# A change to a kernel

A Trainium2 kernel in raw Bass. Each change is traced through the code before it is run; then its result is given, and at the end why.

## The inputs

From the reference program:

~~~python
kernel_name = 'mk_vit_tower_cls_d2_tok_img1024_r4_d69e80'
~~~

The reference program's inputs, by name, type and shape:

~~~text
x: float32 [8, 512, 256, 4]
cls_tok: float32 [1, 1, 256]
L0_tok_weight: float32 [256, 4]
L0_tok_weighted_sum: float32 [256, 256]
L0_attn_sf_w: float32 [256, 256]
L0_attn_sf_b: float32 [256]
L0_attn_mask: float32 [256, 256]
L0_attn_wq: float32 [256, 256]
L0_attn_bq: float32 [256]
L0_attn_wk: float32 [256, 256]
L0_attn_bk: float32 [256]
L0_attn_wv: float32 [256, 256]
L0_attn_bv: float32 [256]
L0_attn_wo: float32 [256, 256]
L0_attn_bo: float32 [256]
L0_attn_ff1_w: float32 [1024, 256]
L0_attn_ff1_b: float32 [1024]
L0_attn_ff2_w: float32 [256, 1024]
L0_attn_ff2_b: float32 [256]
L0_attn_g1: float32 [256]
L0_attn_b1: float32 [256]
L0_attn_g2: float32 [256]
L0_attn_b2: float32 [256]
L0_attn_g3: float32 [256]
L0_attn_b3: float32 [256]
L0_ffn_w_gate: float32 [704, 256]
L0_ffn_w_up: float32 [704, 256]
L0_ffn_w_down: float32 [256, 704]
L1_attn_w_in: float32 [1024, 256]
L1_attn_b_in: float32 [1024]
L1_attn_w_conv: float32 [512, 1, 4]
L1_attn_b_conv: float32 [512]
L1_attn_w_xproj: float32 [32, 512]
L1_attn_w_dt: float32 [16, 512]
L1_attn_b_dt: float32 [16]
L1_attn_w_out: float32 [256, 512]
L1_ffn_W_qkv: float32 [256, 768]
L1_ffn_b_qkv: float32 [768]
L1_ffn_W_gate: float32 [256, 8]
L1_ffn_b_gate: float32 [8]
L1_ffn_W_experts: float32 [8, 256, 256]
L1_ffn_b_experts: float32 [8, 256]
~~~

## The kernel

This version passes the check below. Parts that the changes do not touch are left out, as marked.

~~~python
import concourse.bass as bass
from concourse import mybir
from contextlib import ExitStack
import numpy as np
FP32 = mybir.dt.float32
BF16 = mybir.dt.bfloat16
U32 = mybir.dt.uint32
ALU = mybir.AluOpType
ACT = mybir.ActivationFunctionType
AX = mybir.AxisListType.X
P = 128
B, S, D, DP1 = 8, 512, 256, 4
# ... lines 13 to 15 left out
I4 = 704
BLK = 16
DI, DS, DC = 2 * D, 16, 4
E = 8
TB = S // P
NT = 1 + B * TB
# ... lines 22 to 29 left out
def tiles(eng, peeled=3, tail=0):
    for s in range(peeled):
        yield s, s % 2, s // 2
    with eng.Fori(0, (NT - peeled - tail) // 2) as i:
        yield 2 * i + peeled, 1, i + peeled // 2
        yield 2 * i + peeled + 1, 0, i + peeled // 2 + 1
    for s in range(NT - tail, NT):
        yield s, s % 2, s // 2
def known(s):
    return s if isinstance(s, int) else 9
def past(eng, sem, value):
    if not isinstance(value, int) or value > 0:
        eng.wait_ge(sem, value)
class Chain:
    def __init__(self, eng, sem, base=0):
        self.eng, self.sem, self.base, self.n = eng, sem, base, 0
    def did(self, ins):
        ins.then_inc(self.sem, 1)
        self.n += 1
    def wait(self):
        self.eng.wait_ge(self.sem, self.base + self.n)
    def link(self, ins):
        self.did(ins)
        self.wait()
class Area:
    def __init__(self, nc, name):
        self.nc, self.name, self.ctx, self.used = nc, name, ExitStack(), []
        self.ctx.callback(self.clear)
    def sb(self, name, shape, dt=FP32):
        return self.ctx.enter_context(self.nc.sbuf_tensor(f"{self.name}_{name}", shape, dt))
    def sem(self, name):
        self.used.append(self.nc.alloc_semaphore(f"{self.name}_{name}"))
        return self.used[-1]
# ... lines 63 to 70 left out
def col(env, name, k=0):
    a, n = COLS[name]
    return env.cols[:, a + k:a + k + 1]
class Ahead:
    def __init__(self, region, sem):
        self.region, self.sem, self.at, self.loads = region, sem, 0, []
# ... lines 77 to 90 left out
    def row(self, src):
# ... lines 92 to 94 left out
    def rows(self, src):
# ... lines 96 to 99 left out
    def start(self, sp):
        for dst, src in self.loads:
            sp.dma_start(dst, src).then_inc(self.sem, 16)
    def wait(self, eng):
        eng.wait_ge(self.sem, 16 * len(self.loads))
def load_weight(sp, dst, src, sem):
    sp.dma_start(dst, src.rearrange("(k p) o -> p k o", p=P)).then_inc(sem, 16)
def pass_constants(nc, env, io):
    a = Area(nc, "const")
    with a.ctx:
# ... lines 110 to 113 left out
        def _(sp):
# ... lines 115 to 117 left out
            sp.dma_start(env.h[0:B, 0, :], io["cls_tok"][0].to_broadcast([B, D])).then_inc(s_in, 16)
# ... lines 119 to 126 left out
def pass_tokens(nc, env, io):
    a = Area(nc, "tok")
    KT = DP1 * KD
    ps = env.ps
    with a.ctx:
# ... lines 132 to 137 left out
        bias = a.sb("bias", [P, D])
# ... lines 139 to 143 left out
        mv = a.sb("mv", [P, 2, 2])
        rs = a.sb("rs", [P, 2, 2])
        t1 = a.sb("t1", [P, 4])
        s_w, s_fold, s_bias, s_wr, s_bc = (a.sem(n) for n in ("w", "fold", "bias", "wr", "bc"))
        s_xin = a.sems("xin", 4)
        s_tok0 = a.sem("tok0")
        s_tok, s_h, s_stat, s_rs, s_x0, s_x0b, s_z, s_T, s_zT, s_sf, s_x, c_dve, c_pool = (
            a.sem(n) for n in ("tok", "h", "stat", "rs", "x0", "x0b", "z", "T", "zT", "sf", "x", "c_dve", "c_pool"))
        block = a.block()
        @block.sync
        def _(sp):
            load_weight(sp, wsT[:, :, :], io["wsT"], s_w)
            sp.dma_start(wd[:, :, :], io["wdT"].rearrange("d o -> (d o)").rearrange("(a n) -> a n", a=1)
                         .to_broadcast([P, DP1 * D]).rearrange("p (d o) -> p d o", d=DP1)).then_inc(s_w, 16)
# ... lines 158 to 170 left out
        def _(pe):
# ... lines 172 to 176 left out
            def tok(s, u, n, part):
                if known(s) == 0:
                    return
                pe.wait_ge(s_xin[2 * part + u], 16 * n + 16 * u)
# ... lines 181 to 185 left out
                last.then_inc(s_tok if part else s_tok0, 1)
            def transposes(s, u):
                pe.wait_ge(s_z, s + 1)
# ... lines 189 to 193 left out
                last.then_inc(s_T, 1)
# ... lines 195 to 213 left out
        def _(act):
            def take_zT(s, u):
                act.wait_ge(s_T, s + 1)
# ... lines 217 to 220 left out
            nc.scalar.copy(bias[:, :], ps[:, 6, 0:D]).then_inc(s_bc, 1)
# ... lines 222 to 228 left out
        def _(pool):
            pool.wait_ge(s_bc, 1)
            for s, u, n in tiles(pool):
                ch = Chain(pool, c_pool, 5 * s)
                pool.wait_ge(s_stat, s + 1)
                if known(s) >= 2:
                    pool.wait_ge(s_z, s - 1)
# ... lines 236 to 238 left out
                ch.link(nc.gpsimd.tensor_tensor(t1[:, 1:2], rs[:, u, 0:1], rs[:, u, 0:1], ALU.mult))
                ch.link(nc.gpsimd.tensor_tensor(t1[:, 2:3], t1[:, 1:2], var, ALU.mult))
                ch.link(nc.gpsimd.tensor_tensor(t1[:, 3:4], t1[:, 2:3], env.eps[:, :], ALU.add))
                nc.gpsimd.tensor_tensor(rs[:, u, 1:2], t1[:, 3:4], env.mhalf[:, :], ALU.pow).then_inc(s_rs, 1)
                pool.wait_ge(s_x0, s + 1)
                nc.gpsimd.tensor_tensor(env.x[:, s, :], x0[:, u, :], bias[:, :], ALU.add).then_inc(s_x0b, 1)
        @block.vector
        def _(dve):
# ... lines 247 to 251 left out
            for k in range(KD):
                last = nc.vector.tensor_copy(b_rep[:, k, :], col(env, "b1", k).to_broadcast([P, P]))
# ... lines 254 to 261 left out
            for s, u, n in tiles(dve, 5):
                ch = Chain(dve, c_dve, s)
# ... lines 264 to 266 left out
                nc.vector.memset(env.gap[0:1, :], 0.0)
                nc.vector.bn_aggr(mv[:, u, :], st[:, :]).then_inc(s_stat, 1)
                dve.wait_ge(s_rs, s + 1)
                if known(s) >= 2:
                    dve.wait_ge(s_x0b, s - 1)
                    dve.wait_ge(s_T, s - 1)
                nc.vector.tensor_scalar(x0[:, u, :], env.h[:, s, :], mv[:, u, 0:1], rs[:, u, 0:1],
                                        ALU.subtract, ALU.mult).then_inc(s_x0, 1)
                dve.wait_ge(s_x0, s + 1)
                nc.vector.tensor_scalar(z[:, u, :], x0[:, u, :], rs[:, u, 1:2], None, ALU.mult).then_inc(s_z, 1)
# ... lines 277 to 280 left out
class Norm:
    def __init__(self, nc, env, a):
        self.nc, self.env = nc, env
        self.st = a.sb("st", [P, 2, 6])
        self.mv = a.sb("mv", [P, 2, 2])
        self.rs = a.sb("rs", [P, 2])
        self.ve = a.sb("ve", [P, 2])
        self.z = a.sb("z", [P, 2, D])
        self.s_stat, self.s_rs, self.s_z, self.c_dve, self.c_pool = (
            a.sem(n) for n in ("stat", "rs", "z", "c_ln", "c_rs"))
    def on_pool(self, pool, s, u):
        nc, env = self.nc, self.env
        pool.wait_ge(self.s_stat, s + 1)
        if known(s) >= 2:
            pool.wait_ge(self.s_z, s - 1)
        nc.gpsimd.tensor_tensor(self.ve[:, u:u + 1], self.mv[:, u, 1:2], env.eps[:, :], ALU.add).then_inc(self.c_pool, 1)
        pool.wait_ge(self.c_pool, s + 1)
        nc.gpsimd.tensor_tensor(self.rs[:, u:u + 1], self.ve[:, u:u + 1], env.mhalf[:, :], ALU.pow).then_inc(self.s_rs, 1)
    def stats(self, dve, src, s, u):
        nc, env = self.nc, self.env
        nc.vector.bn_stats(self.st[:, u, :], src).then_inc(self.c_dve, 1)
        dve.wait_ge(self.c_dve, s + 1)
        nc.vector.memset(env.gap[0:1, :], 0.0)
        nc.vector.bn_aggr(self.mv[:, u, :], self.st[:, u, :]).then_inc(self.s_stat, 1)
    def apply(self, dve, src, s, u, s_T):
        dve.wait_ge(self.s_rs, s + 1)
        if known(s) >= 2:
            dve.wait_ge(s_T, s - 1)
        self.nc.vector.tensor_scalar(self.z[:, u, :], src, self.mv[:, u, 0:1], self.rs[:, u:u + 1],
                                     ALU.subtract, ALU.mult).then_inc(self.s_z, 1)
QK_W = 4 * P
def pass_qkv(nc, env, io):
    a = Area(nc, "qkv")
    ps = env.ps
    with a.ctx:
# ... lines 316 to 324 left out
        ln = Norm(nc, env, a)
        s_rep, s_pb, s_bias, s_fold, s_kbd = (a.sem(n) for n in ("rep", "pb", "bias", "fold", "kbd"))
        s_T, s_zT, s_qk, s_v, s_qkf, s_p0, s_rest, s_p1, s_p2, s_va, s_c, s_cls = (
# ... lines 328 to 334 left out
        def _(sp):
# ... lines 336 to 339 left out
            for s, u, n in tiles(sp, 5):
# ... lines 341 to 354 left out
        def _(pe):
            pe.wait_ge(s_rep, 1)
            pre.wait(pe)
# ... lines 358 to 365 left out
            def transposes(s, u):
                pe.wait_ge(ln.s_z, s + 1)
                if known(s) >= 2:
                    pe.wait_ge(s_zT, s - 1)
                for k in range(KD):
                    last = nc.tensor.transpose(ps[:, u, k * P:(k + 1) * P], ln.z[:, u, k * P:(k + 1) * P],
                                               env.ident[:, :])
                last.then_inc(s_T, 1)
# ... lines 374 to 398 left out
            for s, u, n in tiles(pe, 5):
# ... lines 400 to 408 left out
        def _(act):
# ... lines 410 to 413 left out
            def take_zT(s, u):
                act.wait_ge(s_T, s + 1)
# ... lines 416 to 418 left out
            def take_qk(s, u, n):
# ... lines 420 to 426 left out
                for m in range(4):
                    last = nc.scalar.activation(qkf[:, u, m * P:(m + 1) * P], ps[:, 2 + u, m * P:(m + 1) * P],
                                                ACT.Identity, bias=bias_qk[:, m:m + 1])
# ... lines 430 to 435 left out
            def take_class(s, u, n):
# ... lines 437 to 439 left out
                nc.scalar.activation(cls_s[:, u, :], ps[0:NH, 6 + u, 0:P], ACT.Relu).then_inc(s_cls, 1)
            for s, u, n in tiles(act, 5):
# ... lines 442 to 450 left out
        def _(pool):
            def third(s, u):
                pool.wait_ge(s_p1, s + 1)
                nc.gpsimd.tensor_tensor(parts[:, u, 2, :], rest[:, u, :], parts[:, u, 1, :], ALU.subtract)\
                    .then_inc(s_p2, 1)
            for s, u, n in tiles(pool, 5):
                ln.on_pool(pool, s, u)
# ... lines 458 to 462 left out
        def _(dve):
            for k in range(KD):
                last = nc.vector.tensor_copy(b_rep[:, k, :], col(env, "b2", k).to_broadcast([P, P]))
# ... lines 466 to 479 left out
            def split(s, u):
                dve.wait_ge(s_p0, s + 1)
                past(dve, s_p2, s - 1)
                nc.vector.tensor_tensor(rest[:, u, :], qkf[:, u, :], parts[:, u, 0, :], ALU.subtract).then_inc(s_rest, 1)
                dve.wait_ge(s_rest, s + 1)
                nc.vector.tensor_copy(parts[:, u, 1, :], rest[:, u, :]).then_inc(s_p1, 1)
            def value(s, u, n):
# ... lines 487 to 497 left out
            ln.stats(dve, env.x[:, 0, :], 0, 0)
            for s, u, n in tiles(dve, 5, 2):
                ln.apply(dve, env.x[:, s, :], s, u, s_T)
                if known(s) < NT - 1:
                    ln.stats(dve, env.x[:, s + 1, :], s + 1, 1 - u)
                if known(s) >= 2:
# ... lines 504 to 506 left out
                    value(s - 2, u, n - 1)
            for s in (NT - 2, NT - 1):
                split(s, s % 2)
                value(s, s % 2, s // 2)
HG = 4
NG = NH // HG
HALF = NH // 2
PQ = (0, 0, 0, 1, 1, 2)
PK = (0, 1, 2, 0, 1, 0)
def load_half(sp, io, b, half, qs, ks, v, cls_w, sem):
    heads = slice(half * HALF, (half + 1) * HALF)
    for c in range(len(PQ)):
        for m, dst, part in ((half, qs, PQ[c]), (2 + half, ks, PK[c])):
            src = io["qk_parts"][part, m, :, bass.ds(1 + TB * b, TB), :].rearrange("(h d) n t -> d h (n t)", d=HD)
            sp.dma_start(dst[HD * c:HD * (c + 1), :, :], src).then_inc(sem, 16)
# ... lines 522 to 525 left out
def pass_causal(nc, env, io):
    a = Area(nc, "causal")
    ps = env.ps
    R = HD * len(PQ)
    with a.ctx:
        qs = a.sb("qs", [R, 2, HALF, S], BF16)
# ... lines 532 to 546 left out
        s_sc, s_relu, s_p = (a.sems(n, HG) for n in ("sc", "relu", "p"))
# ... lines 548 to 551 left out
        def _(sp):
# ... lines 553 to 556 left out
            for half in range(2):
                load_half(sp, io, 0, half, qs[:, half], ks[:, half], v[:, half], cls_w[:, half, :], s_load[half])
            env.ahead["mlp"].start(sp)
            with sp.Fori(1, B) as b:
                for half in range(2):
                    sp.wait_ge(s_pv, STEPS * (b - 1) + STEPS // 2 * (half + 1))
                    load_half(sp, io, b, half, qs[:, half], ks[:, half], v[:, half], cls_w[:, half, :], s_load[half])
        @block.tensor
        def _(pe):
# ... lines 566 to 573 left out
            def scores(b, g, kt):
                q = STEPS * b + TB * g + kt
                half, hh = g // 2, HG * (g % 2)
                if kt == 0 and g % 2 == 0:
                    pe.wait_ge(s_load[half], 16 * LOADS * (b + 1))
                for j in range(HG):
                    past(pe, s_p[j] if j % 2 else s_relu[j], q)
                    nc.tensor.matmul(ps[:, j, kt * P:S], ks[:, half, hh + j, kt * P:(kt + 1) * P],
                                     qs[:, half, hh + j, kt * P:S], start=True, stop=True).then_inc(s_sc[j], 1)
# ... lines 583 to 586 left out
            def values(b, g, kt):
                q = STEPS * b + TB * g + kt
                half, hh = g // 2, HG * (g % 2)
                bank = 4 + g % 2
                for j in range(HG):
                    pe.wait_ge(s_p[j], q + 1)
                    last = nc.tensor.matmul(ps[2 * HD * j:2 * HD * j + HD + 1, bank, kt * P:S],
                                            v[:, half, kt, (hh + j) * (HD + 1):(hh + j + 1) * (HD + 1)],
# ... lines 595 to 626 left out
        def _(act):
            def weigh(b, g, kt):
                q = STEPS * b + TB * g + kt
                for j in (0, 2):
                    act.wait_ge(s_sc[j], q + 1)
                    past(act, s_pv, q - 1)
                    nc.scalar.activation(w[:, j, kt % 2, 0:S - kt * P], ps[:, j, kt * P:S], ACT.Relu).then_inc(s_relu[j], 1)
# ... lines 634 to 661 left out
        def _(dve):
            ch = Chain(dve, c_dve)
# ... lines 664 to 670 left out
            ch.link(nc.vector.reciprocal(c8[:, 2, :], c8[:, 1, :]))
            ch.link(nc.vector.tensor_tensor(c8[:, 3, :], c8[:, 0, :], c8[:, 2, :], ALU.mult))
            dve.wait_ge(s_w, 64)
            nc.vector.tensor_tensor(env.o[0:B, 0, :].rearrange("p (h d) -> p h d", d=HD),
                                    v0[0:B, :].rearrange("p (h d) -> p h d", d=HD + 1)[:, :, 0:HD],
                                    c8[:, 3, :].rearrange("p (h a) -> p h a", a=1).to_broadcast([B, NH, HD]), ALU.mult)
# ... lines 677 to 687 left out
            def divide(b, g):
# ... lines 689 to 691 left out
                ch = Chain(dve, c_dve, 5 + 2 * n)
                ch.link(nc.vector.tensor_scalar(den[:, 0, :, :], sums[:, :, :, HD:HD + 1].rearrange("p t j d -> p t (j d)"),
                                                1e-9, None, ALU.add))
                ch.link(nc.vector.reciprocal(den[:, 1, :, :], den[:, 0, :, :]))
                for t in range(TB):
                    o = env.o[:, 1 + TB * b + t, HG * HD * g:HG * HD * (g + 1)].rearrange("p (j d) -> p j d", d=HD)
                    last = nc.vector.tensor_tensor(o, sums[:, t, :, 0:HD],
                                                   den[:, 1, t, :].rearrange("p (j a) -> p j a", a=1)
                                                   .to_broadcast([P, HG, HD]), ALU.mult)
# ... lines 701 to 714 left out
MAGIC = 1.5 * 2.0 ** 22
KI = 6
IP = KI * P
class Quantizer:
    def __init__(self, ch, x, val, spacing, small):
        def blocks(v):
            return v.rearrange("p (n k) -> p n k", k=BLK)
        nb = val.shape[-1] // BLK
        self.ch, self.val, self.spacing = ch, val, spacing
        self.x_blocks, self.val_blocks = blocks(x), blocks(val)
        self.top, self.sc, self.ri, self.r1 = (small[:, i, 0:nb] for i in range(4))
        self.each = [v.rearrange("p (n a) -> p n a", a=1).to_broadcast([P, nb, BLK]) for v in (self.ri, self.sc)]
def round_blocks(nc, rows, done):
    for q in rows:
        q.ch.did(nc.vector.tensor_reduce(q.top, q.x_blocks, AX, ALU.max, apply_absolute_value=True))
    for q in rows:
        q.ch.wait()
        q.ch.did(nc.vector.tensor_scalar(q.sc, q.top, 1.0 / 6.0, 1e-12, ALU.mult, ALU.max))
    for q in rows:
        q.ch.wait()
        q.ch.did(nc.vector.reciprocal(q.r1, q.sc))
    for q in rows:
        q.ch.wait()
        q.ch.did(nc.vector.tensor_scalar(q.ri, q.r1, 1.0 - 2.0 ** -23, None, ALU.mult))
    for q in rows:
        q.ch.wait()
        q.ch.did(nc.vector.tensor_tensor(q.val_blocks, q.x_blocks, q.each[0], ALU.mult))
    for q in rows:
        q.ch.wait()
        q.ch.did(nc.vector.tensor_scalar(q.spacing.bitcast(U32), q.val.bitcast(U32), 0x7F800000, None, ALU.bitwise_and))
    for q in rows:
        q.ch.wait()
        q.ch.did(nc.vector.tensor_scalar(q.spacing, q.spacing, 1.0, MAGIC, ALU.max, ALU.mult))
    for q in rows:
        q.ch.wait()
        q.ch.did(nc.vector.tensor_tensor(q.val, q.val, q.spacing, ALU.add))
    for q, sem in zip(rows, done):
# ... lines 752 to 757 stand in the diff
    KF = FF // P
    T_O, T_Z, X2, FA, FB, F2 = range(6)
    with a.ctx:
        pre = env.ahead["mlp"]
        wo, f1, f2, bo, b2 = pre.wo, pre.f1, pre.f2, pre.bo, pre.b2
        b1 = a.sb("b1", [P, KF])
        oT = a.sb("oT", [P, D])
        zT = a.sb("zT", [P, D])
        f = a.sb("f", [P, KF, P])
        os = a.sb("os", [P, 2, D])
        fp4 = env.ahead["fp4"]
        PIECE = 3 * KI * D // (NT - 1)
        wv, wsp = a.sb("wv", [P, PIECE]), a.sb("wsp", [P, PIECE])
        w_small = a.sb("w_small", [P, 4, PIECE // BLK])
        c_w, s_wr = a.sem("c_w"), a.sem("wr")
        ln = Norm(nc, env, a)
        s_b1, s_b1c, s_g, s_os = (a.sem(n) for n in ("b1s", "b1c", "g", "os"))
        s_A, s_oT, s_xb, s_B, s_x2, s_C, s_zT, s_fa, s_fb, s_ra, s_rb, s_F2, s_hx, s_h, c_pool = (
# ... lines 776 to 781 left out
        def _(pe):
            pre.wait(pe)
# ... lines 784 to 802 left out
            def turn_z(s, u):
                pe.wait_ge(ln.s_z, s + 1)
                past(pe, s_zT, s)
                for k in range(KD):
                    last = nc.tensor.transpose(ps[:, T_Z, k * P:(k + 1) * P], ln.z[:, u, k * P:(k + 1) * P],
                                               env.ident[:, :])
                last.then_inc(s_C, 1)
            def up(s):
                pe.wait_ge(s_zT, s + 1)
                for half, bank, free, done in ((0, FA, s_ra, s_fa), (1, FB, s_rb, s_fb)):
                    past(pe, free, s)
                    for m in range(4):
                        for k in range(KD):
                            f0 = (4 * half + m) * P
                            last = nc.tensor.matmul(ps[:, bank, m * P:(m + 1) * P], f1[:, k, f0:f0 + P],
                                                    zT[:, k * P:(k + 1) * P], start=(k == 0), stop=(k == KD - 1))
                    last.then_inc(done, 1)
# ... lines 820 to 827 left out
            for s, u, n in tiles(pe):
# ... lines 829 to 838 left out
        def _(act):
            def relu_a(s):
                act.wait_ge(s_fa, s + 1)
                past(act, s_F2, s)
                for m in range(4):
                    last = nc.scalar.activation(f[:, m, :], ps[:, FA, m * P:(m + 1) * P], ACT.Relu, bias=b1[:, m:m + 1])
                last.then_inc(s_ra, 1)
            act.wait_ge(s_b1c, 1)
            for s, u, n in tiles(act):
# ... lines 848 to 857 left out
        def _(pool):
            pre.wait(pool)
# ... lines 860 to 864 left out
            for s, u, n in tiles(pool, 3, 2):
# ... lines 866 to 868 left out
                ln.on_pool(pool, s, u)
# ... lines 870 to 874 left out
        def _(dve):
# ... lines 876 to 893 left out
            def round_weights(n):
                if isinstance(n, int) and n == 0:
                    fp4.wait(dve)
                piece = fp4.region[:, bass.ds(PIECE * n, PIECE)]
                q = Quantizer(Chain(dve, c_w, RLINKS * n), piece, wv[:, :], wsp[:, :], w_small)
                env.take_wait_dve()
                round_blocks(nc, (q,), (s_wr,))
                dve.wait_ge(s_wr, n + 1)
                nc.vector.tensor_tensor(piece.rearrange("p (n k) -> p n k", k=BLK), q.val_blocks, q.each[1], ALU.mult)
            for s, u, n in tiles(dve):
# ... lines 904 to 908 left out
                dve.wait_ge(s_x2, s + 1)
                env.take_wait_dve()
                ln.stats(dve, env.x[:, s, :], s, u)
                ln.apply(dve, env.x[:, s, :], s, u, s_C)
                if known(s) >= 1:
                    add_h(s - 1)
                    round_weights(s - 1)
            relu_b(NT - 1)
            add_h(NT - 1)
def pass_fp4(nc, env, io):
    a = Area(nc, "fp4")
    ps = env.ps
    GW = I4 // 2
    T_Z, G0, U0, T_H, DN = 0, 1, 3, 5, 7
    with a.ctx:
        pre = env.ahead["fp4"]
        wg = a.sb("wg", [P, KD, IP])
        wu = a.sb("wu", [P, KD, IP])
# ... lines 927 to 940 stand in the diff
        s_wT, s_wc = (a.sem(n) for n in ("wT", "wc"))
# ... lines 942 to 947 stand in the diff
            env.ahead["ssm"].start(sp)
            env.ahead["scan"].start(sp)
        @block.tensor
        def _(pe):
            for n in range(3):
                past(pe, s_wc, n - 1)
                for b in range(KI):
                    for k in range(KD):
                        src = pre.wn[n][:, b, k * P:(k + 1) * P] if n < 2 else pre.wn[n][:, k, b * P:(b + 1) * P]
                        at = b * KD + k
                        last = nc.tensor.transpose(ps[:, 3 * (n % 2) + at // 4, at % 4 * P:(at % 4 + 1) * P], src, env.ident[:, :])
                last.then_inc(s_wT, 1)
            pe.wait_ge(s_wc, 3)
            def turn_z(s):
                pe.wait_ge(s_zq, s + 1)
                past(pe, s_zT, s)
                for k in range(KD):
                    last = nc.tensor.transpose(ps[:, T_Z, k * P:(k + 1) * P], zq[:, k * P:(k + 1) * P], env.ident[:, :])
                last.then_inc(s_T, 1)
            def gate_up(s, part):
# ... lines 968 to 974 stand in the diff
                                                   w[:, k, c:c + GW], start=(k == 0), stop=(k == KD - 1))
                    last.then_inc(s_gu, 1)
            def turn_h(s):
                pe.wait_ge(s_hq, s + 1)
                past(pe, s_hT, s)
                for k in range(KI):
                    last = nc.tensor.transpose(ps[:, T_H + k // 4, k % 4 * P:(k % 4 + 1) * P], hq[:, k * P:(k + 1) * P],
                                               env.ident[:, :])
                last.then_inc(s_TH, 1)
            def down(s):
                pe.wait_ge(s_hT, s + 1)
                past(pe, s_h, s)
                for k in range(KI):
                    last = nc.tensor.matmul(ps[:, DN, 0:D], hT[:, k, :], wd[:, k, :], start=(k == 0), stop=(k == KI - 1))
                last.then_inc(s_dn, 1)
            for s, u, n in tiles(pe, 5):
                turn_z(s)
                if known(s) >= 3:
# ... lines 993 to 996 left out
                gate_up(s, 1)
            for s in range(NT - 3, NT):
                turn_h(s)
                down(s)
        @block.scalar
        def _(act):
            for n in range(3):
                act.wait_ge(s_wT, n + 1)
                for k in range(KD):
                    if n < 2:
                        dst = (wg, wu)[n][:, k, :].rearrange("p (b t) -> p b t", t=P)
                    else:
                        dst = wd[:, :, k * P:(k + 1) * P]
                    src = ps[:, 3 * (n % 2):3 * (n % 2) + 3, :].rearrange("p c (b k t) -> p (c b) k t", k=KD, t=P)[:, :, k, :]
                    last = nc.scalar.copy(dst, src)
                last.then_inc(s_wc, 1)
            def take_hT(s):
                act.wait_ge(s_TH, s + 1)
# ... lines 1015 to 1043 stand in the diff
                nb = val.shape[-1] // BLK
                nc.gpsimd.tensor_tensor(blocks(out), blocks(val[:, u, :]),
                                        small[:, u, 1, :].rearrange("p (n a) -> p n a", a=1).to_broadcast([P, nb, BLK]),
                                        ALU.mult).then_inc(done, 1)
            def scale_z(s, u):
# ... lines 1049 to 1094 stand in the diff
SEQ = 1 + S
A_IN, B_IN, DT_IN, X_IN, Z_IN = range(5)
def pass_ssm_in(nc, env, io):
    a = Area(nc, "ssm")
    ps = env.ps
    X0, Z16, T0, PR = 0, 4, 5, 7
    H = DC - 1
    with a.ctx:
        pre = env.ahead["ssm"]
        w_in, w_pr, b_z = pre.w_in, pre.w_pr, pre.b_z
        zT = a.sb("zT", [P, KD, S])
        xb = a.sb("xb", [P, MI, H + S])
        cv = a.sb("cv", [P, MI, S])
        xs = a.sb("xs", [P, MI, S])
        z16 = a.sb("z16", [DS, S])
        pr = a.sb("pr", [3 * DS, S])
        ln = Norm(nc, env, a)
        s_xb, s_T, s_zT, s_in, s_zin, s_z16, s_cv, s_xs, s_pr, s_prs, c_dve = (
            a.sem(n) for n in ("xb", "T", "zTs", "in", "zin", "z16s", "cvs", "xss", "prs", "prc", "c_dve"))
# ... lines 1114 to 1118 left out
        def _(sp):
            env.ahead["moe"].start(sp)
            def batch(b):
# ... lines 1122 to 1136 left out
                rows = bass.ds(b * DS, DS)
                sp.wait_ge(s_z16, n)
                sp.dma_start(io["ssm"][Z_IN, rows, 1:SEQ], z16[:, :]).then_inc(s_oz, 16)
                sp.wait_ge(s_xs, MI * n)
                sp.dma_start(io["ssm"][X_IN, rows, 1:SEQ], xs[0:DS, 0, :]).then_inc(s_ox, 16)
                sp.wait_ge(s_prs, n)
                sp.dma_start(io["ssm"][0:3, rows, 1:SEQ], pr[:, :]).then_inc(s_op, 16)
# ... lines 1144 to 1152 left out
        def _(pe):
            pre.wait(pe)
            def turn(b):
                w = width(b)
                for t in range(1 if w == B else TB):
                    s = 0 if w == B else 1 + TB * b + t
                    bank = T0 if w == B else T0 + (1 + t) % 2
                    pe.wait_ge(ln.s_z, s + 1)
                    past(pe, s_zT, s - 1)
                    for k in range(KD):
                        last = nc.tensor.transpose(ps[:, bank, k * P:(k + 1) * P],
                                                   ln.z[:, 0 if w == B else (1 + t) % 2, k * P:(k + 1) * P], env.ident[:, :])
                    last.then_inc(s_T, 1)
# ... lines 1166 to 1200 left out
        def _(act):
            pre.wait(act)
            def take_zT(b):
                n = b + 1
                w = width(b)
                for t in range(1 if w == B else TB):
                    s = 0 if w == B else 1 + TB * b + t
                    bank = T0 if w == B else T0 + (1 + t) % 2
                    act.wait_ge(s_T, s + 1)
                    if t == 0:
                        past(act, s_zin, n)
                    nc.scalar.copy(zT[:, :, t * P:(t + 1) * P], ps[:, bank, 0:D].rearrange("p (k t) -> p k t", k=KD))\
                        .then_inc(s_zT, 1)
            def take_in(b):
                n = b + 1
                w = width(b)
                for m in range(MI):
                    act.wait_ge(s_in, MI * n + m + 1)
                    past(act, s_cv, MI * (n - 1) + m + 1)
                    nc.scalar.activation(xb[:, m, H:H + w], ps[:, X0 + m, 0:w], ACT.Identity,
                                         bias=col(env, "b_in", m)).then_inc(s_xb, 1)
                act.wait_ge(s_zin, n + 1)
                past(act, s_oz, 16 * n)
                nc.scalar.activation(z16[:, 0:w], ps[0:DS, Z16, 0:w], ACT.Identity, bias=b_z[:, :]).then_inc(s_z16, 1)
            def silu(b):
                n = b + 1
                w = width(b)
                for m in range(MI):
# ... lines 1229 to 1232 left out
                    nc.scalar.activation(xs[:, m, 0:w], cv[:, m, 0:w], ACT.Silu, bias=col(env, "b_conv", m)).then_inc(s_xs, 1)
# ... lines 1234 to 1255 left out
        def _(pool):
            for s, u, n in tiles(pool):
                ln.on_pool(pool, s, u)
        @block.vector
        def _(dve):
            def norm(b):
                if isinstance(b, int) and b == -1:
                    ln.stats(dve, env.h[:, 0, :], 0, 0)
                    ln.apply(dve, env.h[:, 0, :], 0, 0, s_T)
                    return
                for t in range(TB + 1):
                    s = 1 + TB * b + t
                    if t < TB:
                        ln.stats(dve, env.h[:, s, :], s, (1 + t) % 2)
                    if t:
                        ln.apply(dve, env.h[:, s - 1, :], s - 1, t % 2, s_T)
            def convolve(b):
                n = b + 1
                w = width(b)
                for m in range(MI):
                    ch = Chain(dve, c_dve, 4 + (DC - 1) * (MI * (n - 1) + m)) if w == S else None
# ... lines 1277 to 1283 left out
                    for j in range(1, DC):
                        ins = nc.vector.scalar_tensor_tensor(cv[:, m, :], xb[:, m, j:j + S], wc[j], cv[:, m, :],
# ... lines 1286 to 1293 left out
            ch = Chain(dve, c_dve)
            for m in range(MI):
                ch.did(nc.vector.tensor_copy(xb[:, m, H - 1:H], xb[:, m, H:H + 1]))
            ch.wait()
# ... lines 1298 to 1303 left out
def pass_scan(nc, env, io):
    a = Area(nc, "scan")
    ps = env.ps
    with a.ctx:
# ... lines 1308 to 1322 left out
        def _(act):
            act.wait_ge(s_in, 16)
            pre.wait(act)
            nc.scalar.activation(t[:, ABS, :], x[:, DT_IN, :], ACT.Abs, bias=b_dt[:, :]).then_inc(s_u, 1)
            nc.scalar.activation(t[:, AABS, :], x[:, A_IN, :], ACT.Abs).then_inc(s_u, 1)
            act.wait_ge(s_u, 2)
            nc.scalar.activation(t[:, EX, :], t[:, ABS, :], ACT.Exp, scale=-1.0).then_inc(s_e, 1)
            act.wait_ge(s_e, 1)
            nc.scalar.activation(t[:, LN1, :], t[:, EX, :], ACT.Ln, bias=1.0).then_inc(s_l, 1)
            act.wait_ge(s_m, 1)
            nc.scalar.activation(t[:, AA, :], t[:, M, :], ACT.Exp, scale=-1.0).then_inc(s_a, 1)
# ... lines 1334 to 1351 left out
        def _(dve):
            ch = Chain(dve, c_dve)
            nc.vector.memset(y0[:, :], 0.0)
            pre.wait(dve)
# ... lines 1356 to 1382 left out
def pass_moe(nc, env, io):
    a = Area(nc, "moe")
    ps = env.ps
    T_Z, QK, V, T_C, CS, E0, BE = 0, 1, 2, 3, 4, 5, 7
    with a.ctx:
# ... lines 1388 to 1402 left out
        ln = Norm(nc, env, a)
        s_fold, s_kq, s_kq0, s_half = (a.sem(n) for n in ("fold", "kqs", "kq0", "half"))
        s_T, s_zT, s_g, s_mx, s_ex, s_comb, s_qk, s_v, s_qkf, s_p0, s_rest, s_p1, s_p2, s_va, s_c, s_cs = (
# ... lines 1406 to 1412 left out
        def _(sp):
            for s, u, n in tiles(sp, 5):
# ... lines 1415 to 1423 left out
        def _(pe):
            pe.wait_ge(s_fold, 1)
            def transposes(s, u):
                pe.wait_ge(ln.s_z, s + 1)
                past(pe, s_zT, s)
                for k in range(KD):
                    last = nc.tensor.transpose(ps[:, T_Z, k * P:(k + 1) * P], ln.z[:, u, k * P:(k + 1) * P], env.ident[:, :])
                last.then_inc(s_T, 1)
# ... lines 1432 to 1482 left out
            for s, u, n in tiles(pe, 5):
# ... lines 1484 to 1488 left out
        def _(act):
            act.wait_ge(s_fold, 1)
            def of(s, u, n):
                act.wait_ge(s_mx, s + 1)
                nc.scalar.activation(g[:, u, 1, :], g[:, u, 0, :], ACT.Exp, bias=g1[:, u, 0:1],
# ... lines 1494 to 1502 left out
                for m in range(4):
                    bias = bias_q[:, m:m + 1] if m < 2 else col(env, "bk1", m - 2)
                    last = nc.scalar.activation(qkf[:, u, m * P:(m + 1) * P], ps[:, QK, m * P:(m + 1) * P],
                                                ACT.Identity, bias=bias)
# ... lines 1507 to 1512 left out
            for s, u, n in tiles(act, 5):
                act.wait_ge(s_T, s + 1)
# ... lines 1515 to 1521 left out
        def _(pool):
            def third(s, u):
                pool.wait_ge(s_p1, s + 1)
                nc.gpsimd.tensor_tensor(parts[:, u, 2, :], rest[:, u, :], parts[:, u, 1, :], ALU.subtract)\
                    .then_inc(s_p2, 1)
            for s, u, n in tiles(pool, 5):
                ln.on_pool(pool, s, u)
# ... lines 1529 to 1533 left out
        def _(dve):
            nc.vector.memset(v[:, :, :, :], 1.0)
            pre.wait(dve)
# ... lines 1537 to 1539 left out
            def across(x):
                return x.rearrange("p (a j) -> p a j", a=1).to_broadcast([P, E, E])
            def down(x):
                return x.rearrange("p (i a) -> p i a", a=1).to_broadcast([P, E, E])
            def gate(s, u, n):
                ch = Chain(dve, c_g, GL * s)
                dve.wait_ge(s_v, s + 1)
                ch.link(nc.vector.tensor_tensor(g[:, u, 0, :], ps[:, V, D:D + E], b_g, ALU.add))
                nc.vector.tensor_reduce(g1[:, u, 0:1], g[:, u, 0, :], AX, ALU.max, negate=True).then_inc(s_mx, 1)
# ... lines 1549 to 1552 left out
                if known(s) < NT - 2:
                    ln.stats(dve, env.h[:, s + 2, :], s + 2, u)
                dve.wait_ge(s_ex, s + 1)
                ch.link(nc.vector.reciprocal(g1[:, u, 2:3], g1[:, u, 1:2]))
# ... lines 1557 to 1561 left out
                ch.link(nc.vector.tensor_reduce(rank[:, :], rk[:, 1, :, :], AX, ALU.add))
                ch.link(nc.vector.scalar_tensor_tensor(g[:, u, 3, :], rank[:, :], 1.5, g[:, u, 2, :], ALU.is_lt, ALU.mult))
                dve.sem_inc(s_comb, 1)
            def split(s, u):
                dve.wait_ge(s_p0, s + 1)
                nc.vector.tensor_tensor(rest[:, u, :], qkf[:, u, :], parts[:, u, 0, :], ALU.subtract).then_inc(s_rest, 1)
                dve.wait_ge(s_rest, s + 1)
                nc.vector.tensor_copy(parts[:, u, 1, :], rest[:, u, :]).then_inc(s_p1, 1)
            def keep_class():
# ... lines 1571 to 1573 left out
                for k in range(KD):
                    for w in range(2):
                        for t in range(TB):
                            last = nc.vector.tensor_tensor(
                                kq[:, k, :, w, :].rearrange("p (b t) h -> p b t h", t=TB)[:, :, t, :],
                                env.head_mask[:, k, :].rearrange("p (a h) -> p a h", a=1).to_broadcast([P, B, NH]),
                                env.qk0[:, 2 - 2 * w + k, :].rearrange("p (b a) -> p b a", a=1).to_broadcast([P, B, NH]),
                                ALU.mult)
                last.then_inc(s_kq, 1)
            def add_experts(s, u, pair):
                dve.wait_ge(s_E, 4 * s + pair + 1)
                for e in (2 * pair, 2 * pair + 1):
                    ins = nc.vector.scalar_tensor_tensor(env.h[:, s, :], ps[:, E0 + pair % 2, e % 2 * D:(e % 2 + 1) * D],
# ... lines 1587 to 1593 left out
            def of(s, u, n):
                gate(s, u, n)
                add_experts(s, u, 0)
                if known(s) < NT - 2:
                    ln.apply(dve, env.h[:, s + 2, :], s + 2, u, s_T)
# ... lines 1599 to 1616 left out
class Slot:
    def __init__(self, s, i=None):
        self.s, self.i = s, i
# ... lines 1620 to 1641 left out
def pass_attend(nc, env, io):
    a = Area(nc, "attend")
    ps = env.ps
    R = HD * len(PQ)
    VW = HALF * (HD + 1)
    KR, NR, QR = 0, 32, 64
    CTX, MISC, MX = 4, 5, 6
    with a.ctx:
        qs = env.o.bitcast(BF16)[0:R + 3, 0:NT - 1, :].rearrange("p (a h) t -> p a h t", a=4)
# ... lines 1651 to 1679 left out
        s_msc, s_mx, s_nm, s_A, s_AT, s_np, s_D1, s_P, s_ps, s_B, s_PT, s_C, s_t2, s_D, s_oc, s_oo = (
            a.sem(n) for n in ("msc", "mxs", "nm", "A", "AT", "np", "D1", "P", "pss", "B", "PT", "C", "t2", "D",
                               "ocs", "oo"))
        s_sc, s_p = (a.sems(n, HG) for n in ("sc", "p"))
# ... lines 1684 to 1690 left out
        def _(sp):
# ... lines 1692 to 1694 left out
            def load(b, half, buf):
                for c in range(len(PQ)):
                    for m, dst, part in ((half, qs, PQ[c]), (2 + half, ks, PK[c])):
                        src = io["qk_parts"][part, m, :, bass.ds(1 + TB * b, TB), :].rearrange("(h d) n t -> d h (n t)", d=HD)
                        sp.dma_start(dst[HD * c:HD * (c + 1), buf, :, :], src).then_inc(s_load[buf], 16)
# ... lines 1700 to 1708 left out
            for x in slots(sp, UNITS // 4 - 2):
                if x.has(1):
# ... lines 1711 to 1714 left out
                    for c in range(3):
                        sp.dma_start(qs[R + c:R + c + 1, x.buf(1), :, :], nparts[NR:NR + HALF, c, :]).then_inc(s_nmd[u], 16)
# ... lines 1717 to 1736 left out
        def _(pe):
# ... lines 1738 to 1756 left out
            def scores(x, k, j):
# ... lines 1758 to 1763 left out
                nc.tensor.matmul(ps[:, j, :], ks[:, x.buf(2), HG * g + j, kt * P:(kt + 1) * P],
                                 qs[:, x.buf(2), HG * g + j, :], start=True, stop=True).then_inc(s_sc[j], 1)
# ... lines 1766 to 1839 left out
        def _(act):
# ... lines 1841 to 1844 left out
            for x in slots(act):
                c, u = x.n(1), x.half(1)
                for k in range(STEPS):
# ... lines 1848 to 1864 left out
                    if k == 2 and x.has(1):
# ... lines 1866 to 1870 left out
                        nc.scalar.activation(pc[:, :], turned[KR:KR + HALF, :], ACT.Exp, bias=m1[:, 2:3]).then_inc(s_P, 1)
# ... lines 1872 to 1878 left out
        def _(pool):
            def add(group, parity, b, g):
                pool.wait_ge(s_n, group + 1)
                pool.sem_inc(s_took, 1)
                rows = bass.ds(1 + TB * b, TB)
# ... lines 1884 to 1895 left out
        def _(dve):
# ... lines 1897 to 1910 left out
            def largest(x):
# ... lines 1912 to 1914 left out
                rows = bass.ds(TB * x.b(0), TB)
                at = x.half(0) * HALF
                env.take_wait_dve()
                nc.vector.tensor_tensor(mm[:, :, :], mx[:, :, :], env.cs[:, rows, at:at + HALF], ALU.max).then_inc(c_max, 1)
# ... lines 1919 to 1922 left out
                nc.vector.tensor_copy(side[:, :, KR:KR + HALF], env.cs[:, rows, NH + at:NH + at + HALF]).then_inc(s_nm, 1)
            CL = 5 + 1 + 1
            def parts(x):
# ... lines 1926 to 1930 left out
                minus = turned[NR:NR + HALF, :]
# ... lines 1932 to 1935 left out
                nc.vector.tensor_tensor(p[2], rest, p[1], ALU.subtract).then_inc(s_np, 1)
# ... lines 1937 to 1952 left out
            def class_divide(x):
# ... lines 1954 to 1957 left out
                row = ps[0:1, MISC, 0:VW].rearrange("p (h d) -> p h d", d=HD + 1)
# ... lines 1959 to 1962 left out
            def divide(group, parity):
# ... lines 1964 to 1966 left out
                nc.vector.reciprocal(den[:, :, :], sums[:, :, :, HD:HD + 1].rearrange("p t j d -> p t (j d)")).then_inc(c_div, 1)
# ... lines 1968 to 1973 left out
            for x in slots(dve):
                for k in range(STEPS):
                    if x.has(0):
                        for t in range(TB):
                            dve.wait_ge(s_msc, MAXIMA * x.n(0) + 4 * k + t + 1)
                            nc.vector.tensor_reduce(mx[:, t, k:k + 1], ps[:, MX + t % 2, :], AX, ALU.max).then_inc(s_mx, 1)
# ... lines 1980 to 1999 left out
        env = Lasting()
        env.h = keep.sb("h", [P, NT, D])
        env.x = keep.sb("x", [P, NT, D])
        env.cs = keep.sb("cs", [P, NT - 1, 2 * NH])
        env.o = keep.sb("o", [P, NT, D])
        env.ident = keep.sb("ident", [P, P])
        env.cols = keep.sb("cols", [P, NCOLS])
        env.ones = keep.sb("ones", [P, P])
        env.mhalf = keep.sb("mhalf", [P, 1])
        env.eps = keep.sb("eps", [P, 1])
        env.qk0 = keep.sb("qk0", [P, 4, B])
        env.kbd = keep.sb("kbd", [P, KD, NH])
        env.head_mask = keep.sb("head_mask", [P, KD, NH])
        env.gap = keep.sb("gap", [P, 1])
        env.ps = keep.ctx.enter_context(nc.psum_tensor("ps", [P, 8, 512], FP32))
        env.gap_pool = keep.sb("gap_pool", [P, 1])
# ... lines 2016 to 2019 left out
        env.take_wait_dve, env.take_wait_pool = take_wait_dve, take_wait_pool
        env.early = [keep.sb("early0", [P, 6400]), keep.sb("early1", [P, 5400])]
        env.ahead = {}
# ... lines 2023 to 2046 left out
def kernel(**inputs):
# ... lines 2048 to 2055 left out
    def row(name):
# ... lines 2057 to 2117 left out
~~~

## The check

Each version is built for the chip and then run in the instruction-level simulator with its race detector on. The run must end, and the outputs must be finite and agree with the reference within bounds. A version can fail by a data race, a semaphore race, a deadlock, NaN or inf, wrong values, a read of memory that it has not written, or a refusal by the build. The simulator fills memory that was never written with NaN and refuses most reads of bytes that still belong to an earlier tile.

## Change 1, to the kernel above

~~~diff
--- before.py
+++ after.py
@@ -752,6 +752,39 @@
         q.ch.wait()
         nc.vector.tensor_tensor(q.val, q.val, q.spacing, ALU.subtract).then_inc(sem, 1)
 RLINKS = 8
+class Rounder:
+    def __init__(self, ch, x, val, spacing, gap, small):
+        def blocks(v):
+            return v.rearrange("p (n k) -> p n k", k=BLK)
+        nb = val.shape[-1] // BLK
+        self.ch, self.val, self.spacing, self.gap = ch, val, spacing, gap
+        self.x_blocks, self.val_blocks = blocks(x), blocks(val)
+        self.top, self.sc, self.r1 = (small[:, i, 0:nb] for i in range(3))
+        self.each = self.r1.rearrange("p (n a) -> p n a", a=1).to_broadcast([P, nb, BLK])
+BELOW = 1.0 - 2.0 ** -23
+def normalize_blocks(nc, rows, masked):
+    for q in rows:
+        q.ch.did(nc.vector.tensor_reduce(q.top, q.x_blocks, AX, ALU.max, apply_absolute_value=True))
+    for q in rows:
+        q.ch.wait()
+        q.ch.did(nc.vector.tensor_scalar(q.sc, q.top, 1.0 / 6.0, 1e-12, ALU.mult, ALU.max))
+    for q in rows:
+        q.ch.wait()
+        q.ch.did(nc.vector.reciprocal(q.r1, q.sc))
+    for q in rows:
+        q.ch.wait()
+        q.ch.did(nc.vector.scalar_tensor_tensor(q.val_blocks, q.x_blocks, BELOW, q.each, ALU.mult, ALU.mult))
+    for q, sem in zip(rows, masked):
+        q.ch.wait()
+        nc.vector.tensor_scalar(q.spacing.bitcast(U32), q.val.bitcast(U32), 0x7F800000, None, ALU.bitwise_and).then_inc(sem, 1)
+def snap_blocks(dve, nc, rows, gaps, done):
+    for q, (sem, value) in zip(rows, gaps):
+        dve.wait_ge(sem, value)
+        q.ch.did(nc.vector.scalar_tensor_tensor(q.val, q.gap, MAGIC, q.val, ALU.add, ALU.add))
+    for q, sem in zip(rows, done):
+        q.ch.wait()
+        nc.vector.scalar_tensor_tensor(q.val, q.val, MAGIC, q.gap, ALU.subtract, ALU.subtract).then_inc(sem, 1)
+NLINKS = 5
 def pass_mlp(nc, env, io):
     a = Area(nc, "mlp")
     ps = env.ps
@@ -927,14 +960,18 @@
         wd = a.sb("wd", [P, KI, D])
         zv = a.sb("zv", [P, 2, D])
         zsp = a.sb("zsp", [P, 2, D])
+        z = a.sb("zn", [P, 2, D])
+        nm = a.sb("nm", [P, 2])
+        nb = a.sb("nb", [P, 2])
+        minus = a.sb("minus", [P, 2])
         z_small = a.sb("z_small", [P, 2, 4, D // BLK])
         hv = a.sb("hv", [P, 2, I4])
         hsp = a.sb("hsp", [P, 2, I4])
         h_small = a.sb("h_small", [P, 2, 4, I4 // BLK])
         zq = a.sb("zq", [P, D])
         zT = a.sb("zT", [P, D])
-        sg, su, hh = (env.o[:, n * KI:(n + 1) * KI, :].rearrange("p k d -> p (k d)")[:, 0:2 * I4]
-                      .rearrange("p (u f) -> p u f", u=2) for n in range(3))
+        sg, hh, hgap, zgap = (env.o[:, n * KI:(n + 1) * KI, :].rearrange("p k d -> p (k d)")[:, 0:2 * f]
+                              .rearrange("p (u f) -> p u f", u=2) for n, f in enumerate((I4, I4, I4, D)))
         hq = a.sb("hq", [P, IP])
         hT = a.sb("hT", [P, KI, P])
         ln = Norm(nc, env, a)
@@ -942,6 +979,8 @@
         s_zq, s_T, s_zT, s_gu, s_sg, s_hh, s_hq, s_TH, s_hT, s_dn, s_h, s_zr, s_hr, c_z, c_h = (
             a.sem(n) for n in ("zq", "T", "zTs", "gu", "sgs", "hhs", "hqs", "TH", "hTs", "dn", "hs", "zr", "hr",
                                "c_z", "c_h"))
+        s_rs, s_z, s_zm, s_hm, s_zg, s_hg, c_rs, s_minus, s_free = (
+            a.sem(n) for n in ("rsd", "zn", "zm", "hm", "zg", "hg", "c_rsd", "minus", "free"))
         block = a.block()
         @block.sync
         def _(sp):
@@ -968,7 +1007,7 @@
                 if part == 0:
                     pe.wait_ge(s_zT, s + 1)
                 for i, bank, w in ((0, G0, wg), (1, G0 + 1, wg)) if part == 0 else ((2, U0, wu), (3, U0 + 1, wu)):
-                    past(pe, s_sg, 4 * s - 3 + i)
+                    past(pe, *((s_sg, 2 * s - 1 + i) if part == 0 else (s_hh, 2 * s - 3 + i)))
                     c = i % 2 * GW
                     for k in range(KD):
                         last = nc.tensor.matmul(ps[:, bank, 0:GW], zT[:, k * P:(k + 1) * P],
@@ -1015,29 +1054,52 @@
                 past(act, s_dn, s)
                 nc.scalar.copy(hT[:, 0:4, :], ps[:, T_H, :].rearrange("p (k t) -> p k t", t=P))
                 nc.scalar.copy(hT[:, 4:KI, :], ps[:, T_H + 1, 0:2 * P].rearrange("p (k t) -> p k t", t=P)).then_inc(s_hT, 1)
-            for s, u, n in tiles(act, 5):
+            def apply(s, u):
+                act.wait_ge(s_rs, s + 1)
+                past(act, s_zr, s - 1)
+                nc.scalar.activation(z[:, u, :], env.h[:, s, :], ACT.Identity, bias=nb[:, u:u + 1],
+                                     scale=ln.rs[:, u:u + 1]).then_inc(s_z, 1)
+            def gaps_h(s, u):
+                act.wait_ge(s_hm, s + 1)
+                nc.scalar.activation(hgap[:, u, :], hsp[:, u, :], ACT.Relu, bias=minus[:, 0:1], scale=MAGIC).then_inc(s_hg, 1)
+            def gaps_z(s, u):
+                act.wait_ge(s_zm, s + 1)
+                nc.scalar.activation(zgap[:, u, :], zsp[:, u, :], ACT.Relu, bias=minus[:, 0:1], scale=MAGIC).then_inc(s_zg, 1)
+            act.wait_ge(s_minus, 1)
+            apply(0, 0)
+            for s, u, n in tiles(act, 5, 2):
+                if known(s) >= 3:
+                    gaps_h(s - 3, 1 - u)
+                gaps_z(s, u)
+                if known(s) < NT - 1:
+                    apply(s + 1, 1 - u)
                 act.wait_ge(s_T, s + 1)
                 past(act, s_gu, 4 * s)
                 nc.scalar.copy(zT[:, :], ps[:, T_Z, 0:D]).then_inc(s_zT, 1)
                 if known(s) >= 3:
                     take_hT(s - 3)
-                for i, (bank, dst, fn) in enumerate(((G0, sg, ACT.Silu), (G0 + 1, sg, ACT.Silu),
-                                                     (U0, su, ACT.Identity), (U0 + 1, su, ACT.Identity))):
+                past(act, s_hh, 2 * s - 2)
+                for i in range(2):
                     act.wait_ge(s_gu, 4 * s + i + 1)
-                    if i == 0:
-                        past(act, s_hh, s - 1)
-                    c = i % 2 * GW
-                    nc.scalar.activation(dst[:, u, c:c + GW], ps[:, bank, 0:GW], fn).then_inc(s_sg, 1)
+                    c = i * GW
+                    nc.scalar.activation(sg[:, u, c:c + GW], ps[:, G0 + i, 0:GW], ACT.Silu).then_inc(s_sg, 1)
             for s in range(NT - 3, NT):
+                gaps_h(s, s % 2)
                 take_hT(s)
         @block.gpsimd
         def _(pool):
             def blocks(v):
                 return v.rearrange("p (n k) -> p n k", k=BLK)
-            def product(s, u):
-                pool.wait_ge(s_sg, 4 * s + 4)
-                past(pool, s_hr, s - 1)
-                nc.gpsimd.tensor_tensor(hh[:, u, :], sg[:, u, :], su[:, u, :], ALU.mult).then_inc(s_hh, 1)
+            def statistics(s, u):
+                pool.wait_ge(ln.s_stat, s + 1)
+                past(pool, s_z, s - 1)
+                pool.wait_ge(s_minus, 1)
+                nc.gpsimd.tensor_tensor(ln.ve[:, u:u + 1], ln.mv[:, u, 1:2], env.eps[:, :], ALU.add)
+                nc.gpsimd.tensor_tensor(nm[:, u:u + 1], ln.mv[:, u, 0:1], minus[:, 1:2], ALU.mult).then_inc(c_rs, 1)
+                pool.wait_ge(c_rs, 2 * s + 1)
+                nc.gpsimd.tensor_tensor(ln.rs[:, u:u + 1], ln.ve[:, u:u + 1], env.mhalf[:, :], ALU.pow).then_inc(c_rs, 1)
+                pool.wait_ge(c_rs, 2 * s + 2)
+                nc.gpsimd.tensor_tensor(nb[:, u:u + 1], nm[:, u:u + 1], ln.rs[:, u:u + 1], ALU.mult).then_inc(s_rs, 1)
             def scale(s, u, rounded, val, small, free, out, done):
                 pool.wait_ge(rounded, s + 1)
                 past(pool, free, s)
@@ -1049,46 +1111,59 @@
                 scale(s, u, s_zr, zv, z_small, s_T, zq[:, :], s_zq)
             def scale_h(s, u):
                 scale(s, u, s_hr, hv, h_small, s_TH, hq[:, 0:I4], s_hq)
-            ln.on_pool(pool, 0, 0)
+            statistics(0, 0)
             for s, u, n in tiles(pool, 5, 2):
                 if known(s) < NT - 1:
-                    ln.on_pool(pool, s + 1, 1 - u)
-                if known(s) >= 2:
-                    product(s - 2, u)
+                    statistics(s + 1, 1 - u)
                 scale_z(s, u)
                 if known(s) >= 3:
                     scale_h(s - 3, 1 - u)
             for s in range(NT - 3, NT):
-                if s > NT - 3:
-                    product(s, s % 2)
                 scale_h(s, s % 2)
         @block.vector
         def _(dve):
             nc.vector.memset(hq[:, I4:IP], 0.0)
+            nc.vector.memset(minus[:, 0:1], -MAGIC)
+            nc.vector.memset(minus[:, 1:2], -1.0).then_inc(s_minus, 1)
             def row_z(s, u):
-                dve.wait_ge(ln.s_z, s + 1)
+                dve.wait_ge(s_z, s + 1)
                 past(dve, s_zq, s - 1)
-                return Quantizer(Chain(dve, c_z, RLINKS * s), ln.z[:, u, :], zv[:, u, :], zsp[:, u, :], z_small[:, u])
+                return Rounder(Chain(dve, c_z, NLINKS * s), z[:, u, :], zv[:, u, :], zsp[:, u, :], zgap[:, u, :], z_small[:, u])
             def row_h(s, u):
-                dve.wait_ge(s_hh, s + 1)
+                dve.wait_ge(s_hh, 2 * s + 2)
                 past(dve, s_hq, s - 1)
-                return Quantizer(Chain(dve, c_h, RLINKS * s), hh[:, u, :], hv[:, u, :], hsp[:, u, :], h_small[:, u])
+                return Rounder(Chain(dve, c_h, NLINKS * s), hh[:, u, :], hv[:, u, :], hsp[:, u, :], hgap[:, u, :], h_small[:, u])
+            def product(s, u):
+                for i in range(2):
+                    dve.wait_ge(s_gu, 4 * s + 3 + i)
+                    if i == 0:
+                        dve.wait_ge(s_sg, 2 * s + 2)
+                    c = i * GW
+                    nc.vector.tensor_tensor(hh[:, u, c:c + GW], ps[:, U0 + i, 0:GW], sg[:, u, c:c + GW], ALU.mult).then_inc(s_hh, 1)
             def add_h(s):
                 dve.wait_ge(s_dn, s + 1)
                 nc.vector.tensor_tensor(env.h[:, s, :], ps[:, DN, 0:D], env.h[:, s, :], ALU.add).then_inc(s_h, 1)
             ln.stats(dve, env.h[:, 0, :], 0, 0)
             for s, u, n in tiles(dve, 5, 2):
-                ln.apply(dve, env.h[:, s, :], s, u, s_T)
                 if known(s) < NT - 1:
+                    if known(s) >= 1:
+                        dve.wait_ge(s_rs, s)
                     ln.stats(dve, env.h[:, s + 1, :], s + 1, 1 - u)
-                if known(s) >= 3:
-                    round_blocks(nc, (row_h(s - 3, 1 - u), row_z(s, u)), (s_hr, s_zr))
-                else:
-                    round_blocks(nc, (row_z(s, u),), (s_zr,))
+                rows = [(row_h(s - 3, 1 - u), s_hm, (s_hg, s - 2), s_hr)] if known(s) >= 3 else []
+                rows.append((row_z(s, u), s_zm, (s_zg, s + 1), s_zr))
+                qs, masked, gaps, done = zip(*rows)
+                normalize_blocks(nc, qs, masked)
+                if known(s) >= 2:
+                    product(s - 2, u)
+                snap_blocks(dve, nc, qs, gaps, done)
                 if known(s) >= 4:
                     add_h(s - 4)
             for s in range(NT - 3, NT):
-                round_blocks(nc, (row_h(s, s % 2),), (s_hr,))
+                row = (row_h(s, s % 2),)
+                normalize_blocks(nc, row, (s_hm,))
+                if s > NT - 3:
+                    product(s, s % 2)
+                snap_blocks(dve, nc, row, ((s_hg, s + 1),), (s_hr,))
                 add_h(s - 1)
             add_h(NT - 1)
 MI = DI // P
~~~

### Trace

1. The diff, hunk by hunk.
   - Module level: `Rounder`, `normalize_blocks`, `snap_blocks`, `NLINKS = 5`. Rounding is split, and the magic addend comes from a `gap` buffer.
   - Buffers in `pass_fp4`: `zn`, `nm`, `nb`, `minus` are added. `su` is dropped, and `sg, hh, hgap, zgap` are four views of `env.o`.
   - Nine semaphores are added; `s_free` has no printed use.
   - PE `gate_up`: the bank-free wait becomes `s_sg` for G0 and `s_hh` for U0.
   - ACT: `apply`, `gaps_h`, `gaps_z` are added, and only the two Silu halves remain.
   - Pool: `statistics` replaces `ln.on_pool`, and `product` is removed with its waits on `s_sg` and `s_hr`.
   - DVE: `product` arrives, reading PSUM banks 3 and 4. `ln.apply` goes. The loop body and the tail loop are rewritten.

2. Views and space. NT = 33 and KI = 6, so each view covers 6 of the 33 rows of `env.o`, and four cover rows 0 to 23. Each has 1536 floats and uses 1408 (2 × 704) or 512. They are disjoint and in bounds. The SBUF growth is about 2 KiB. The persistent buffers printed come to about 154 KB and this pass to about 48 KB, some 10 KB under 208 KiB, so no exact sum is needed. Whether a prefetch region lies in rows 18 to 23 of `env.o` is decided by left-out lines.

3. Arithmetic. Does the new rounding equal the old? For exponent power p, the gap is Relu(MAGIC·p − MAGIC), which is 0 for p ≤ 1 and MAGIC·(p−1) otherwise. `q.gap + MAGIC` is MAGIC·max(p,1) exactly. Adding val rounds to 0.5, 1 or 2 for p = 1, 2, 4. Subtracting MAGIC and then gap is exact: at p = 4 the middle value is near 4.5·2^22, whose spacing is 2, and the remainder is a multiple of 2. The scale used by Pool, `small[:, u, 1, :]`, is still `sc`. Multiplying x by BELOW first, and forming z as h·rs − mean·rs, changes only last bits.

4. Chain counts. `normalize_blocks` does top, sc, r1, val: 4. `snap_blocks` does one more: 5 = `NLINKS`. The masked op increments `s_hm` or `s_zm` instead. The bases 5s agree.

5. Pool `statistics`. `c_rs` gets 2 per tile: the waits are 1 and 2 at s = 0, and 3 and 4 at s = 1. The `ve` op carries no increment of its own; the `nm` op behind it does. Each Pool core keeps its own 16 partitions, and the queue is FIFO by the Trainium skill's PSUM page, so the later `pow`, behind the wait on the `nm` op's increment, reads `ve` on the same core after `nm` has completed. `mv[1-u]` is rewritten by `stats(s+1)` after `dve.wait_ge(s_rs, s)`, meaning `statistics(s-1)` has finished. At s = 1 the wait is 1 and tile 0 is finished. `rs[u]` and `nb[u]` are rewritten after `s_z >= s-1`, so `apply(s-2)` is over. `minus` is written before `s_minus`, on which both ACT and Pool wait.

6. Gap buffers. Could `gaps_h(s)` overwrite `hgap[u]` while snap(s−2) reads it? ACT waits for `s_hm >= s+1`. The DVE reached that masked op after `past(dve, s_hq, s - 1)`, and the scale op behind that count waited for `s_hr >= s-1`, the final op of snap(s−2). The z side is the same with `s_zq`. The masked write of `hsp[u]` at s follows `dve.wait_ge(s_hg, s-1)` in snap(s−2). Both directions are ordered.

7. PSUM frees. For G0 with part 0, i = 0, the value is 2s−1, so the first Silu half of s−1 has completed. For U0 with i = 2, it is also 2s−1, the first half of product(s−1); i = 3 gives 2s, the second half. Each matmul group owns its bank until its reader has counted. `tensor_tensor` in `product` takes one PSUM input and one SBUF input, which is legal for VectorE.

8. DVE main loop by hand. `tiles(dve, 5, 2)` gives s = 0..4, then 13 trips of two for 5..30, then 31 and 32.
   - s = 2: normalize z(2), product(0), `s_hh` to 2.
   - s = 3: `row_h(0)` waits for `s_hh >= 2`, which is met; then product(1), to 4.
   - Middle, s = 15: `row_h(12)` waits for 26. Product(12) ran at s = 14, giving 26. Then product(13).
   - ACT at s = 15 waits for `s_hh >= 28`, product(13), which the DVE issues before `snap_blocks`. ACT's `gaps_h(12)`, `gaps_z(15)` and `apply(16)` come earlier, so no cycle forms.
   - s = 32: `row_h(29)` waits for 60, met by product(29) at s = 31. Product(30) brings `s_hh` to 62.

9. DVE tail, `for s in range(NT - 3, NT)`: s = 30, 31, 32.
   - s = 30: `row_h(30)` waits for `s_hh >= 62`, met. The guard `if s > NT - 3` is false, so no product is issued. Snap waits for `s_hg >= 31`, given by ACT's tail `gaps_h(30, 0)`. Then `add_h(29)`.
   - s = 31: `row = (row_h(s, s % 2),)` executes first, and emits `dve.wait_ge(s_hh, 2 * s + 2)`, that is 64. What has counted by then? Products 0 to 30, two each: 62. Product(31) stands two statements below, after `normalize_blocks`, in the same DVE stream.

10. Is there any other increment of `s_hh`? Pool's `product` is removed in this diff, including its tail call that preceded `scale_h`. The only printed increment is in the DVE `product`. The DVE therefore waits for 64 with the instruction that would supply 63 and 64 queued behind the wait. In the main loop the order normalize, then product is sound, because the product there is for s−2 while the row is s−3, one tile ahead. In the tail both have the same s, so the lead is lost.

11. Who else stops? PE `gate_up(32, 1)` waits for `s_hh >= 2·32 − 3 + 2 = 63`, so it stops too. The rest of PE's work, including `turn_h(30)` onward, follows it. ACT's tail waits for `s_hm >= 32`, and Pool waits for `s_hr >= 32`. Nothing outside can release the DVE.

12. Weighing. The tail self-wait at s = 31 does not depend on timing: the count is 62 against 64 on every schedule. No certain earlier fault was found in arithmetic, races, operands or space. The un-incremented `ve` op is the only softer doubt. The forecast is a deadlock near the end of `pass_fp4`.

Verdict before the run: it deadlocks (chance of passing: 2 in 100).

### Result

The version deadlocked.

~~~text
DeadlockException: Deadlock detected!
simulate(): machine quiescent with 21 timeline(s) still parked — deadlock:
  Core 0: DVE waits for an instruction of its own.
  The program has branches, so an instruction said to be still to come may never run.
  Core 0: DVE is stuck at I-4971 (EventSemaphore, just before kernel.py:767): fp4_hhs (Sem118) is 62 and must be >= 64. DVE I-4983 (TensorTensor, kernel.py:1142) would add 1, but comes 7 instructions after this wait, on the same engine; 3 more instructions would add to it.
  Core 0: SP is stuck at I-5028 (EventSemaphore, just after kernel.py:102): barrier_Pool_Activation_PE_DVE_SP_release (Sem97) is 0 and must be >= 1. PL I-5031 (EventSemaphore, just before kernel.py:67) would add 4, but comes 7 instructions after I-4513, where PL is stuck; 10 more instructions would add to it.
  Core 0: PL is stuck at I-4513 (EventSemaphore, just before kernel.py:1107): fp4_hr (Sem125) is 31 and must be >= 32. DVE I-4989 (TensorScalarPtr, kernel.py:786) would add 1, but comes 10 instructions after I-4971, where DVE is stuck; 1 more instruction would add to it.
  Core 0: ACT is stuck at I-4335 (EventSemaphore, just before kernel.p
~~~

## Trying a fix

Steps 9 and 10 found this fault: DVE's I-4971 is `row_h(31)`, with `fp4_hhs` at 62 against 64, and I-4983 starts the late `product(31)`. Restoring the one-tile lead puts product 31 in trip 30 and product 32 in trip 31.

~~~diff
--- before.py
+++ after.py
@@ -1162,6 +1162,6 @@
                 row = (row_h(s, s % 2),)
                 normalize_blocks(nc, row, (s_hm,))
-                if s > NT - 3:
-                    product(s, s % 2)
+                if s < NT - 1:
+                    product(s + 1, (s + 1) % 2)
                 snap_blocks(dve, nc, row, ((s_hg, s + 1),), (s_hr,))
                 add_h(s - 1)
~~~

`s_hh` is 64 before `row_h(31)` and 66 before `row_h(32)`, and `gate_up(32, 1)` gets its 63 and 64 from trip 30. Each early product writes the half of `hh` whose last normalization has completed. Every product is still issued once, and no space is added. The remaining risk is a fault after this point, or the order of the left-out PE lines; the two together weigh little. Chance of passing: 86 in 100.

The patched version passed the check.

The run confirms that the one-tile lead in the tail cures the deadlock and that nothing it hid fails the check; the patched version was not run on a chip. The patch drops no part of the change and adds no wait: it issues the last two products one trip earlier. No other printed place shows the same slip. The forecast leaves the order of the left-out PE lines as a risk, and the passing run bears that order out.

## Why change 1 failed

The deciding rule comes from the code and the message: an engine's stream cannot pass a wait whose missing increments it issues later itself. The Trainium skill's big-picture page gives each engine one instruction stream with its own program counter, so a chip would hang too. Before the change Pool ran `product` from its own queue, so the DVE's wait could be met from outside.

The trace in hindsight. The forecast was right, and steps 9 and 10 decided it. Recounted, one clause is false: step 11 says that ACT's tail waits for `s_hm >= 32`. `take_hT(30)` comes before `gaps_h(31, 1)` in that tail and waits for `s_TH >= 31`, which only `turn_h(30)` can give, and PE has stopped before it at `gate_up(32, 1)`. ACT therefore stops before it reaches that wait, which does not alter the verdict. The soft doubt over the `ve` op without an increment is not in the message, and the patched version leaves that op as it is; that version passed the simulator, which settles nothing about the chip. Step 2 left the overlap of `env.o` rows 18 to 23 with prefetch regions to left-out lines.

To carry over. When a producer moves onto the engine that waits for its output, run the peeled tail by hand and compare each wait's value with the increments that engine has already issued. A one-tile lead in the main loop does not carry over to the tail by itself: there too each product must be issued before the wait that needs it, a tile ahead or earlier in the same trip.
